# A change to a kernel

A Trainium2 kernel in raw Bass. Each change is traced through the code before it is run; then its result is given, and at the end why.

## The inputs

From the reference program:

~~~python
kernel_name = 'mk_seq_preln_d1_jaxref_r8_30cbd6'
_drawn_inputs = setup_inputs
def setup_inputs(seed: int=0):
    np.random.seed(seed)
    _w = jnp.asarray
    def _L0_attn_setup():
        import jax, jax.numpy as jnp
        import numpy as np
        DIM = 128
        B, N = (8, 512)
        EPS = 1e-06
        key = jax.random.key(seed)
        k1, k2, k3, k4 = jax.random.split(key, 4)
        x = jax.random.normal(k1, (B, N, DIM), dtype=jnp.float32)
        s = 1.0 / np.sqrt(DIM)
        W_qkv = jax.random.uniform(k2, (3 * DIM, DIM), jnp.float32, -s, s)
        W_out = jax.random.uniform(k3, (DIM, DIM), jnp.float32, -s, s)
        b_out = jax.random.uniform(k4, (DIM,), jnp.float32, -s, s)
        return {'x': x, 'W_qkv': W_qkv, 'W_out': W_out, 'b_out': b_out}
    _L0_attn_in = _L0_attn_setup()
    def _L0_ffn_setup():
        import math
        import jax, jax.numpy as jnp
        from jax import lax
        import numpy as np
        E = 16
        K = 2
        CF = 1.25
        key = jax.random.key(seed)
        k0, k1, k2, k3, k4 = jax.random.split(key, 5)
        B, S, D, H = (2, 256, 128, 128)
        scale = 0.02
        return {'x': jax.random.normal(k0, (B, S, D), dtype=jnp.float32), 'router_w': jax.random.normal(k1, (D, E), dtype=jnp.float32) * scale, 'gate_w': jax.random.normal(k2, (E, D, H), dtype=jnp.float32) * scale, 'up_w': jax.random.normal(k3, (E, D, H), dtype=jnp.float32) * scale, 'down_w': jax.random.normal(k4, (E, H, D), dtype=jnp.float32) * scale}
    _L0_ffn_in = _L0_ffn_setup()
    _d = {'L0_attn_x': _L0_attn_in['x'], 'L0_attn_W_qkv': _L0_attn_in['W_qkv'], 'L0_attn_W_out': _L0_attn_in['W_out'], 'L0_attn_b_out': _L0_attn_in['b_out'], 'L0_ffn_router_w': _L0_ffn_in['router_w'], 'L0_ffn_gate_w': _L0_ffn_in['gate_w'], 'L0_ffn_up_w': _L0_ffn_in['up_w'], 'L0_ffn_down_w': _L0_ffn_in['down_w']}
    _x0 = _d['L0_attn_x']
    _d['L0_attn_x'] = jax.random.normal(jax.random.fold_in(jax.random.key(seed), 1), (16, 256, 128), dtype=_x0.dtype)
    del _x0
    return _d
def setup_inputs(seed=0):
    import zlib
    import numpy as np
    out = dict(_drawn_inputs(seed))
    spreads = {}
    factors = {'L0_ffn_router_w': 8.0, 'L0_ffn_gate_w': 8.0, 'L0_ffn_up_w': 8.0, 'L0_ffn_down_w': 8.0}
    for name, (base, spread) in spreads.items():
        noise = np.random.default_rng([zlib.crc32(name.encode()), seed]).standard_normal(out[name].shape)
        drawn = base * np.exp(spread * noise) if base else spread * noise
        out[name] = jnp.asarray(drawn.astype(out[name].dtype))
    for name, factor in factors.items():
        out[name] = (out[name] * factor).astype(out[name].dtype)
    return out
~~~

## The kernel

This version passes the check below. Parts that the changes do not touch are left out, as marked.

~~~python
import concourse.bass as bass
from concourse import mybir
from concourse.alu_op_type import AluOpType as ALU
from contextlib import ExitStack
BLK = 128
def sizes(tokens, experts, choices):
    cap = -(-tokens * choices * 5 // (experts * 4))
    pitch = 2 * tokens
    rows = experts * pitch + BLK
    return cap, pitch, rows
def linear_attention_moe(nc, x, w_qkv, w_out, b_out, router_w, gate_w, up_w, down_w,
                         xbuf, y2, out):
# ... lines 13 to 16 left out
    P = 128
    NB, N, D = x.shape
    TB = N // P
    NT = NB * TB
    E = router_w.shape[1]
    K = 2
    NTOK = NB * N
    CAP, PITCH, _ = sizes(NTOK, E, K)
    SPARE = E * PITCH
    LEV = NTOK // BLK
# ... lines 27 to 32 stand in the diff
    PAIRS = U // 2
    STATIC = K * NTOK // BLK // U
    MINTURNS = STATIC + 1
    MAXN = K * NTOK // BLK + E
    XR, YR, WR = 8, 16, 8
# ... lines 38 to 46 stand in the diff
        def sem(name):
            return ctx.enter_context(nc.semaphore(name))
# ... lines 49 to 57 stand in the diff
        ident = sb("ident", [P, P])
        tri_f = sb("tri_f", [P, P])
        before = sb("before", [P, P], BF16)
        ones_bf = sb("ones_bf", [P, P], BF16)
        ln_eps = sb("ln_eps", [P, 1])
        warm = sb("warm", [P, 1])
        tok_i = sb("tok_i", [P, NT], I32)
# ... lines 65 to 69 left out
        base_bf = sb("base_bf", [P, TB, E], BF16)
        base_e = sb("base_e", [P, E])
        step_i = sb("step_i", [P, LEV], I32)
        step_f = sb("step_f", [P, LEV])
# ... lines 74 to 86 stand in the diff
        wraw = sb("wraw", [P, NT, K])
        under = sb("under", [P, HALF, K, E])
        kept = sb("kept", [P, NT, K])
        wts = sb("wts", [P, NT, K])
        st1 = sb("st1", [P, NT, 6])
# ... lines 92 to 112 stand in the diff
        active = sb("active", [P, LEV, E])
        ones_l = sb("ones_l", [P, LEV * E])
        cum = sb("cum", [P, LEV * E])
        rowv = sb("rowv", [P, LEV * E])
# ... lines 117 to 128 left out
        ye = sb("ye", [P, YR, D])
        dst = sb("dst", [P, YR], U32)
        yg = sb("yg", [P, NT, K, D])
        d_w, d_bias, d_ew = sem("d_w"), sem("d_bias"), sem("d_ew")
# ... lines 133 to 139 stand in the diff
        t_names = ("cnt_ps tail active cum blocks turns rowv match rowp rows_ps rows eblk tables "
                   "z ez esum rsum wraw rank_ps under kept wts").split()
        T = {n: sem("t_" + n) for n in t_names}
        d_tail = sem("d_tail")
# ... lines 144 to 148 left out
        d_yg = [sem(f"d_yg{g}") for g in range(NT // G)]
        f_sum, f_out = sem("f_sum"), sem("f_out")
        p_mul, p_sum, p_out = sem("p_mul"), sem("p_sum"), sem("p_out")
        d_out = sem("d_out")
        def need(eng, s, n):
            if n > 0:
                eng.wait_ge(s, n)
        block = ctx.enter_context(nc.Block())
# ... lines 157 to 172 stand in the diff
                at, engines=[eng.engine], min_val=0, max_val=last,
                skip_runtime_bounds_check_because="DVE makes the table from the experts' numbers and PITCH")[1]
        def turns_of(eng):
            return eng.value_load(turns_i[0:1, 0:1], min_val=0, max_val=-(-MAXN // U) - MINTURNS) + MINTURNS
# ... lines 177 to 189 left out
                step([(divmod(m - k, PAIRS) if 0 <= m - k < PAIRS * STATIC else None) for k in range(3)])
            with eng.Fori(STATIC, turns) as i:
                for m in range(PAIRS + 2):
                    step([((i, m - k) if 0 <= m - k < PAIRS else None) for k in range(3)])
# ... lines 194 to 208 stand in the diff
            sp.wait_ge(c_tail, 3)
            sp.dma_start(xbuf[SPARE:SPARE + BLK, :], tailrows[:, :]).then_inc(d_tail, 16)
            sp.wait_ge(T["tail"], 1)
            _, rows = nc.values_load_multi_w_load_instructions(
                tail_i[0:1, 0:E], engines=[sp.engine], min_val=0, max_val=SPARE - BLK,
                skip_runtime_bounds_check_because="an expert keeps NTOK rows at most of its PITCH")
            for r in rows:
                sp.dma_start(xbuf[bass.ds(r, BLK), :], tailrows[:, :]).then_inc(d_tail, 16)
            sp.wait_ge(T["rows"], 1)
            turns = turns_of(sp)
            first_rows = table_of(sp, row_i, 0, SPARE)
            sp.wait_ge(d_tail, 16 * (E + 1))
            sp.wait_ge(d_sc, 16 * NT * K)
            def load_turn(i, rows):
                for u in range(U):
                    if u % 2 == 0 and (not isinstance(i, int) or i > 0):
                        sp.wait_ge(B["xeT_ps"], pairs_to(sp, i, u // 2 + 1 - PAIRS))
                        held(sp, i)
                        sp.wait_ge(B["dst"], pairs_to(sp, i, u // 2 + 1 - PAIRS))
                        held(sp, i)
                    v = slot_of(i, u, XR)
                    sp.dma_start(xe[:, v, :], xbuf[bass.ds(rows[u], BLK), :]).then_inc(d_xe[v], 16)
            load_turn(0, first_rows)
            for i in range(1, STATIC):
                load_turn(i, table_of(sp, row_i, i, SPARE))
            with sp.Fori(STATIC, turns) as i:
                load_turn(i, table_of(sp, row_i, i, SPARE))
            sp.wait_ge(y_all, 1)
            for g in range(0, NT // G, 2):
                sp.dma_start(yg[:, G * g:G * g + G, :, :], y2_t[:, G * g:G * g + G, :, :]).then_inc(d_yg[g], 16)
# ... lines 239 to 245 stand in the diff
            nc.gpsimd.memset(zeros[:, :], 0.0).then_inc(c_pool, 1)
            nc.gpsimd.memset(ident[:, :], 0.0).then_inc(c_pool, 1)
            nc.gpsimd.memset(tri_f[:, :], 1.0).then_inc(c_pool, 1)
            nc.gpsimd.memset(tailrows[:, :], 0.0).then_inc(c_pool, 1)
            pool.wait_ge(c_pool, 4)
            nc.gpsimd.affine_select(out=ident[:, :], in_=ident[:, :], compare_op=ALU.not_equal, fill=1.0,
# ... lines 252 to 256 left out
            nc.gpsimd.iota(tok_i[:, :], pattern=[[K * P, NT]], base=0, channel_multiplier=K).then_inc(c_pool, 1)
# ... lines 258 to 261 left out
            nc.gpsimd.memset(tailrows[:, TOKEN:TOKEN + 1], float(K * NTOK)).then_inc(c_tail, 1)
            pool.wait_ge(c_tail, 2)
            pool.sem_inc(c_tail, 1)
# ... lines 265 to 270 stand in the diff
                    t, col = TB * g + c // K, (TB * g) * K + c
                    nc.gpsimd.indirect_dma_start(
                        out=xbuf, out_offset=bass.IndirectOffsetOnAxis(ap=slots[:, col:col + 1], axis=0),
                        in_=xf[:, t, :], in_offset=None,
                        bounds_check=last_row, oob_is_err=False).then_inc(d_sc, 16)
            for g in range(NB):
# ... lines 277 to 297 left out
                else:
                    pool.wait_ge(d_ye[v], 16 * (STATIC * U // YR))
            pool.sem_inc(y_all, 1)
# ... lines 301 to 373 stand in the diff
            turns = turns_of(act)
            def xeT_copy(i, p):
                act.wait_ge(B["xeT_ps"], pairs_to(act, i, p + 1))
                held(act, i)
                nc.scalar.activation(xeT[:, p % 2, :], banks[p % 2][:, 0:2 * P], ACT.Copy).then_inc(B["xeT"], 1)
            def silu(i, p):
                act.wait_ge(B["gu_ps"], pairs_to(act, i, p + 1))
                held(act, i)
                nc.scalar.activation(sg[:, p % 2, :], banks[2 + p % 2][:, 0:2 * P], ACT.Silu).then_inc(B["sg"], 1)
            def y_copy(i, p):
# ... lines 384 to 391 left out
                nc.scalar.activation(ye[:, v:v + 2, :], banks[4 + p % 2][:, 0:2 * D].rearrange("p (b d) -> p b d", b=2),
                                     ACT.Copy).then_inc(B["ye"], 1)
            def step(now):
                for stage, pair in zip((xeT_copy, silu, y_copy), now):
                    if pair is not None:
                        stage(*pair)
            in_turns(act, turns, step)
            act.wait_ge(y_all, 1)
            for g in range(1, NT // G, 2):
                act.dma_start(yg[:, G * g:G * g + G, :, :], y2_t[:, G * g:G * g + G, :, :]).then_inc(d_yg[g], 16)
            for j in range(NT):
                if of_pool(j):
                    act.wait_ge(d_yg[j // G], 16)
                    for k in range(K):
                        ins = nc.scalar.activation(yg[:, j, k, :], yg[:, j, k, :], ACT.Copy, scale=wts[:, j, k:k + 1])
                    ins.then_inc(p_mul, 1)
        @block.vector
        def _(dve):
            nc.vector.memset(ln_eps[:, :], LN_EPS).then_inc(c_dve, 1)
            nc.vector.memset(ones_bf[:, :], 1.0).then_inc(c_dve, 1)
            nc.vector.memset(vsb[:, :, :, 0], 1.0).then_inc(c_dve, 1)
            nc.vector.memset(seen[:, 0, :, :], 0.0).then_inc(c_dve, 1)
            nc.vector.memset(ew_sb[:, E, :], 0.0).then_inc(c_dve, 1)
            nc.vector.memset(ones_l[:, :], 1.0).then_inc(c_dve, 1)
            dve.wait_ge(c_pool, 12)
            nc.vector.tensor_copy(before[:, :], tri_f[:, :]).then_inc(c_dve, 1)
            nc.vector.tensor_copy(iota_e[:, :], iota_i[:, :]).then_inc(c_dve, 1)
            nc.vector.tensor_copy(base_bf[:, :, :], base_i[:, :, :]).then_inc(c_dve, 1)
            nc.vector.tensor_copy(base_e[:, :], base_i[:, 0, :]).then_inc(c_dve, 1)
            nc.vector.tensor_copy(xf[:, :, TOKEN], tok_i[:, :]).then_inc(c_dve, 1)
# ... lines 422 to 461 stand in the diff
            def zz_of(q):
                dve.wait_ge(S["den"], q + 1)
                nc.vector.reciprocal(zz[:, q % R, :], den[:, q % R, :]).then_inc(S["zz"], 1)
            def x1_of(q):
                dve.wait_ge(S["zz"], q + 1)
                dve.wait_ge(S["xb"], q + 1)
                for j in range(TB):
                    t = TB * q + j
                    ins = nc.vector.scalar_tensor_tensor(out=xa[:, t, :], in0=attention_sums(q)[:, j, 1:], scalar=zz[:, q % R, j:j + 1],
                                                         in1=xa[:, t, :], op0=ALU.mult, op1=ALU.add)
                ins.then_inc(S["x1"], 1)
# ... lines 473 to 479 stand in the diff
                for j in range(TB):
                    ins = nc.vector.bn_aggr(mv2[:, q % R, j, :], st2[:, q % R, j, :])
# ... lines 482 to 498 stand in the diff
                nc.vector.tensor_tensor(oh[:, tiles(q), :, :], iota_e[:, :].unsqueeze(1).unsqueeze(1).to_broadcast([P, TB, K, E]),
                                        tix[:, q % R, :, 0:K].unsqueeze(3).to_broadcast([P, TB, K, E]),
                                        ALU.is_equal).then_inc(S["oh"], 1)
            def tag_of(q):
                nc.vector.tensor_copy(xf[:, tiles(q), FIRST], tix[:, q % R, :, 0]).then_inc(S["tag"], 1)
            def seen_first(q):
                dve.wait_ge(S["oh"], q + 1)
                need(dve, S["s2"], q)
                nc.vector.tensor_tensor(seen[:, TB * q + 1, :, :], seen[:, TB * q, :, :], oh[:, TB * q, :, :], ALU.add).then_inc(S["s1"], 1)
            def seen_second(q):
                dve.wait_ge(S["s1"], q + 1)
                nc.vector.tensor_tensor(seen[:, TB * q + 2, :, :], seen[:, TB * q + 1, :, :], oh[:, TB * q + 1, :, :],
                                        ALU.add).then_inc(S["s2"], 1)
            def sel_of(q):
                dve.wait_ge(S["rank"], q + 1)
                rows = banks[7][:, 0:TB * E].rearrange("p (t e) -> p t e", t=TB)
                nc.vector.tensor_tensor(sel[:, q % R, :, :, :], rows.unsqueeze(2).to_broadcast([P, TB, K, E]), oh[:, tiles(q), :, :],
                                        ALU.mult).then_inc(S["sel"], 1)
            def slots_of(q):
                dve.wait_ge(S["sel"], q + 1)
# ... lines 519 to 535 stand in the diff
            cnt = banks[6][:, 0:E]
            nc.vector.tensor_tensor(tail_i[:, :], cnt, base_e[:, :], ALU.add).then_inc(T["tail"], 1)
            nc.vector.tensor_tensor(active[:, :, :], cnt.unsqueeze(1).to_broadcast([P, LEV, E]),
                                    step_f[:, :].unsqueeze(2).to_broadcast([P, LEV, E]), ALU.is_gt).then_inc(T["active"], 1)
            dve.wait_ge(T["active"], 1)
            nc.vector.tensor_tensor_scan(cum[:, :], ones_l[:, :], active[:, :, :].rearrange("p b e -> p (b e)"), 0.0,
                                         ALU.mult, ALU.add).then_inc(T["cum"], 1)
            nc.vector.tensor_tensor(lev(rowv), active[:, :, :], rowc[:, :, :], ALU.mult).then_inc(T["rowv"], 1)
# ... lines 544 to 546 left out
            nc.vector.scalar_tensor_tensor(out=match[:, :], in0=cum[:, :], scalar=place1[:, 0:1], in1=rowv[:, :],
                                           op0=ALU.is_equal, op1=ALU.mult).then_inc(T["match"], 1)
            dve.wait_ge(T["blocks"], 1)
# ... lines 550 to 556 stand in the diff
            nc.vector.tensor_scalar(eblk_i[:, :], banks[7][:, 0:P], float(SPARE), 1.0 / PITCH, ALU.add, ALU.mult).then_inc(T["eblk"], 1)
# ... lines 558 to 563 stand in the diff
            def weights_and_targets(i, p):
                if p == 0:
                    experts.clear()
# ... lines 567 to 574 left out
                for u in (2 * p, 2 * p + 1):
# ... lines 576 to 583 left out
                    ins = nc.vector.tensor_scalar(dst[:, w:w + 1], xe[:, r, FIRST:FIRST + 1], of_block, xe[:, r, TOKEN:TOKEN + 1],
                                                  ALU.not_equal, ALU.add)
                ins.then_inc(B["dst"], 1)
            def hidden(i, p):
                dve.wait_ge(B["sg"], pairs_to(dve, i, p + 1))
                held(dve, i)
                nc.vector.tensor_tensor(hT[:, p % 2, :], sg[:, p % 2, :], banks[2 + p % 2][:, 2 * P:4 * P], ALU.mult).then_inc(B["hT"], 1)
            def sums_of_choices():
                dve.wait_ge(T["ez"], 1)
                nc.vector.reduce_sum(esum[:, :], ez[:, :, 0:E], AX).then_inc(T["esum"], 1)
# ... lines 594 to 596 left out
            def raw_weights():
                dve.wait_ge(T["rsum"], 1)
                nc.vector.tensor_tensor(wraw[:, :, :], ez[:, :, E:E + K], rsum[:, :].unsqueeze(2).to_broadcast([P, NT, K]),
                                        ALU.mult).then_inc(T["wraw"], 1)
            def under_capacity(h):
                need(dve, T["kept"], h)
                dve.wait_ge(T["rank_ps"], h + 1)
                ranks = banks[6 + h][:, 0:HALF * K * E].rearrange("p (t k e) -> p t k e", t=HALF, k=K)
                nc.vector.scalar_tensor_tensor(out=under[:, :, :, :], in0=ranks, scalar=float(CAP),
                                               in1=oh[:, h * HALF:(h + 1) * HALF, :, :], op0=ALU.is_lt,
                                               op1=ALU.mult).then_inc(T["under"], 1)
# ... lines 608 to 610 left out
            def weights():
                dve.wait_ge(T["wraw"], 1)
                dve.wait_ge(T["kept"], 2)
                nc.vector.tensor_tensor(wts[:, :, :], wraw[:, :, :], kept[:, :, :], ALU.mult).then_inc(T["wts"], 1)
# ... lines 615 to 639 left out
            mine = [j for j in range(NT) if not of_pool(j)]
            dve.wait_ge(T["wts"], 1)
            for n in range(0, len(mine), 2):
                for j in mine[n:n + 2]:
                    dve.wait_ge(d_yg[j // G], 16)
# ... lines 645 to 649 left out
        def _(pe):
            mm = nc.tensor.matmul
            pe.wait_ge(c_pool, 1)
# ... lines 653 to 665 stand in the diff
                ins.then_inc(S[name], 1)
# ... lines 667 to 709 stand in the diff
                r = banks[7][:, 0:TB * E].rearrange("p (t e) -> p t e", t=TB)
                mm(r, ones_bf[0:1, :], base_bf[0:1, :, :], start=True, stop=False)
                for k in range(K):
                    mm(r, ones_bf[:, :], seen[:, tiles(q), k, :], start=False, stop=False)
# ... lines 714 to 722 stand in the diff
            ins.then_inc(T["cnt_ps"], 1)
            pe.wait_ge(S["sel"], NB)
            pe.wait_ge(T["rowp"], 1)
            mm(banks[7][:, 0:P], rowp[:, 0:1].to_broadcast([P, P]), ident[:, :], start=True, stop=True).then_inc(T["rows_ps"], 1)
            pe.wait_ge(S["x1"], NB)
            def ranks_by_choice(h):
# ... lines 729 to 732 left out
                r = banks[6 + h][:, 0:HALF * K * E]
                t = slice(h * HALF, (h + 1) * HALF)
                mm(r, before[:, :], oh[:, t, :, :].rearrange("p t k e -> p (t k e)"), start=True, stop=False)
                mm(r, ones_bf[:, :], seen[:, t, :, :].rearrange("p t k e -> p (t k e)"), start=False, stop=True).then_inc(T["rank_ps"], 1)
# ... lines 737 to 739 left out
            def transposed(i, p):
# ... lines 741 to 747 left out
                for u in (0, 1):
                    v = slot_of(i, 2 * p + u, XR)
                    ins = nc.tensor.transpose(banks[p % 2][:, u * P:(u + 1) * P], xe[:, v, 0:D], ident[:, :])
                ins.then_inc(B["xeT_ps"], 1)
            def gate_up(i, p):
# ... lines 753 to 759 left out
                for u in (0, 1):
                    for c in range(2):
                        ins = mm(banks[2 + p % 2][:, (2 * c + u) * P:(2 * c + u + 1) * P],
# ... lines 763 to 765 left out
            def down(i, p):
# ... lines 767 to 771 left out
                for u in (0, 1):
                    ins = mm(banks[4 + p % 2][:, u * D:(u + 1) * D], hT[:, p % 2, u * P:(u + 1) * P],
                             ew[:, slot_of(i, 2 * p + u, WR), 2 * D:], start=True, stop=True)
                ins.then_inc(B["y_ps"], 1)
            def step(now):
                for stage, pair in zip((transposed, gate_up, down), now):
                    if pair is not None:
                        stage(*pair)
# ... lines 780 to 784 left out
def kernel(**inputs):
# ... lines 786 to 796 left out
    D = inputs['L0_attn_x'].shape[-1]
    E, K = inputs['L0_ffn_router_w'].shape[1], 2
    T = inputs['L0_attn_x'].shape[0] * inputs['L0_attn_x'].shape[1]
    _, _, rows = sizes(T, E, K)
    xbuf = nc.dram_tensor("expert_rows", (rows, D + 2), f32).ap()
    y2 = nc.dram_tensor("expert_results", (K * T, D), f32).ap()
# ... lines 803 to 806 left out
~~~

## The check

Each version is built for the chip and then run in the instruction-level simulator with its race detector on. The run must end, and the outputs must be finite and agree with the reference within bounds. A version can fail by a data race, a semaphore race, a deadlock, NaN or inf, wrong values, a read of memory that it has not written, or a refusal by the build. The simulator fills memory that was never written with NaN and refuses most reads of bytes that still belong to an earlier tile.

## Change 1, to the kernel above

~~~diff
--- before.py
+++ after.py
@@ -27,6 +27,9 @@
     W = D + 2
     FIRST, TOKEN = D, D + 1
     R = 4
+    XNR = 8
+    DE = D + E
+    VC = D + 2 * E
     ATT_EPS, LN_EPS = 1e-6, 1e-5
     WAKE = 10
     U = 8
@@ -38,9 +41,7 @@
     HALF = NT // 2
     G = 4
     CHUNKS = (0, 1, 4, 10, 16)
-    EARLY_STATS = {0: (2, 3, 4), 1: (5, 6, 7, 8, 9), 2: (10, 11, 12), 3: (13, 14, 15)}
-    LOGS = {0: 1, 2: 2, 4: 3}
-    OFFSETS = {0: 1, 3: 2, 5: 3}
+    GROUPS = (0, 1, 4, 7, 10, 13, 16)
     with ExitStack() as ctx:
         def sb(name, shape, dt=F32):
             return ctx.enter_context(nc.sbuf_tensor(name, shape, dt))
@@ -49,9 +50,11 @@
         banks = [ctx.enter_context(nc.psum_tensor(f"bank{i}", [P, 512], F32)) for i in range(8)]
         wqkv_sb = sb("wqkv_sb", [P, 3, D])
         wout_sb = sb("wout_sb", [P, D])
-        wall = sb("wall", [P, 3, D])
-        woT = sb("woT", [P, D])
-        bias_bc = sb("bias_bc", [P, D])
+        wall = sb("wall", [P, 2 * D + VC])
+        woT = sb("woT", [P, DE])
+        bias_bc = sb("bias_bc", [P, DE])
+        bias_col = sb("bias_col", [P, 1])
+        center = sb("center", [P, P])
         rw_sb = sb("rw_sb", [P, E])
         ew_sb = sb("ew_sb", [P, E + 1, 3 * D])
         zeros = sb("zeros", [P, D])
@@ -74,13 +77,13 @@
         rowc_i = sb("rowc_i", [P, LEV, E], I32)
         rowc = sb("rowc", [P, LEV, E])
         tailrows = sb("tailrows", [P, W])
-        xs = sb("xs", [P, NT, D])
-        xa = sb("xa", [P, NT, D])
+        xs = sb("xs", [P, NT, DE])
+        xa = sb("xa", [P, NT, DE])
         xf = sb("xf", [P, NT, W])
         slots = sb("slots", [P, NT * K], U32)
         oh = sb("oh", [P, NT, K, E], BF16)
         seen = sb("seen", [P, NT + 1, K, E], BF16)
-        lgt = sb("lgt", [P, NT, E + 8])
+        top8 = sb("top8", [P, NT, 8])
         ez = sb("ez", [P, NT, E + K])
         esum = sb("esum", [P, NT])
         rsum = sb("rsum", [P, NT])
@@ -92,21 +95,21 @@
         mv1 = sb("mv1", [P, NT, 2])
         lv1 = sb("lv1", [P, NT])
         rs1 = sb("rs1", [P, NT])
+        sd1 = sb("sd1", [P, NT])
         nb1 = sb("nb1", [P, NT])
         st2 = sb("st2", [P, R, TB, 6])
         mv2 = sb("mv2", [P, R, TB, 2])
         lv2 = sb("lv2", [P, R, TB])
-        rs2 = sb("rs2", [P, R, TB])
+        rs2 = sb("rs2", [P, NT])
         nb2 = sb("nb2", [P, R, TB])
-        xn = sb("xn", [P, R, TB, D])
+        xn = sb("xn", [P, XNR, TB, D])
         xnT = sb("xnT", [P, R, N])
         ksb = sb("ksb", [P, R, TB, D])
         qsb = sb("qsb", [P, R, N])
-        vsb = sb("vsb", [P, R, TB, D + 1])
-        ms = sb("ms", [P, R, D + 1])
+        vsb = sb("vsb", [P, R, TB, DE + 1])
+        ms = sb("ms", [P, R, DE + 1])
         den = sb("den", [P, R, TB])
         zz = sb("zz", [P, R, TB])
-        xfT = sb("xfT", [P, R, N])
         tix = sb("tix", [P, R, TB, 8], U32)
         sel = sb("sel", [P, R, TB, K, E])
         tail_i = sb("tail_i", [P, E], I32)
@@ -133,7 +136,7 @@
         d_x = [sem(f"d_x{i}") for i in range(4)]
         c_pool, c_dve, c_tail = sem("c_pool"), sem("c_dve"), sem("c_tail")
         c_w, c_wc = sem("c_w"), sem("c_wc")
-        names = ("st1 ag1 ln1 rs1 nb1 xb xn T cT KV Q k v q M ms O den zz x1 st2 ag2 ln2 rs2 nb2 xf T2 cT2 R lg mx ix oh tag "
+        names = ("st1 ag1 ln1 rs1 sd1 nb1 xb xn T cT K V Q k v lx q M ms O den zz x1 st2 ag2 ln2 rs2 nb2 xf mx ix oh tag "
                  "s1 s2 rank sel slots").split()
         S = {n: sem("a_" + n) for n in names}
         d_sc = sem("d_sc")
@@ -157,16 +160,14 @@
         x_t = x.rearrange("b (t p) d -> p (b t) d", p=P)
         y2_t = y2.rearrange("(t p k) d -> p t k d", p=P, k=K)
         out_t = out.rearrange("b (t p) d -> p (b t) d", p=P)
-        def run(steps, order):
-            for s in steps:
-                for stage, lag in order:
-                    if 0 <= s - lag < NB:
-                        stage(s - lag)
-        STEPS = range(0, NB + 5)
+        def at(stage, q):
+            if 0 <= q < NB:
+                stage(q)
+        STEPS = range(0, NB + 2)
         def tiles(q):
             return slice(TB * q, TB * q + TB)
-        def chunk_of(q):
-            return next(c for c in range(4) if q < CHUNKS[c + 1])
+        def group_of(q):
+            return next(c for c in range(len(GROUPS) - 1) if q < GROUPS[c + 1])
         def table_of(eng, tab, i, last):
             at = tab[0:1, U * i:U * i + U] if isinstance(i, int) else tab[0:1, bass.ds(U * i, U)]
             return nc.values_load_multi_w_load_instructions(
@@ -194,15 +195,15 @@
         def of_pool(j):
             return j % G == G - 1
         def add_choice(k, j, signal):
-            nc.vector.scalar_tensor_tensor(out=xa[:, j, :], in0=yg[:, j, k, :], scalar=wts[:, j, k:k + 1], in1=xa[:, j, :],
+            nc.vector.scalar_tensor_tensor(out=xa[:, j, 0:D], in0=yg[:, j, k, :], scalar=wts[:, j, k:k + 1], in1=xa[:, j, 0:D],
                                            op0=ALU.mult, op1=ALU.add).then_inc(signal, 1)
         @block.sync
         def _(sp):
             for c in range(4):
-                at = slice(TB * CHUNKS[c], TB * CHUNKS[c + 1])
-                sp.dma_start(xs[:, at, :], x_t[:, at, :]).then_inc(d_x[c], 16)
+                some = slice(TB * CHUNKS[c], TB * CHUNKS[c + 1])
+                sp.dma_start(xs[:, some, 0:D], x_t[:, some, :]).then_inc(d_x[c], 16)
                 if c == 0:
-                    sp.dma_start(bias_bc[:, :], b_out.rearrange("(a d) -> a d", a=1).to_broadcast([P, D])).then_inc(d_bias, 16)
+                    sp.dma_start(bias_bc[:, 0:D], b_out.rearrange("(a d) -> a d", a=1).to_broadcast([P, D])).then_inc(d_bias, 16)
             sp.dma_start(ew_sb[:, 0:E, 0:D], gate_w.rearrange("e d h -> d e h")).then_inc(d_ew, 16)
             sp.dma_start(ew_sb[:, 0:E, D:2 * D], up_w.rearrange("e d h -> d e h")).then_inc(d_ew, 16)
             sp.dma_start(ew_sb[:, 0:E, 2 * D:], down_w.rearrange("e h d -> h e d")).then_inc(d_ew, 16)
@@ -239,7 +240,7 @@
             for g in range(NT // G):
                 sp.wait_ge(f_out, (G - 1) * (g + 1))
                 sp.wait_ge(p_out, g + 1)
-                sp.dma_start(out_t[:, G * g:G * g + G, :], xa[:, G * g:G * g + G, :]).then_inc(d_out, 16)
+                sp.dma_start(out_t[:, G * g:G * g + G, :], xa[:, G * g:G * g + G, 0:D]).then_inc(d_out, 16)
             sp.wait_ge(d_out, 16 * (NT // G))
         @block.gpsimd
         def _(pool):
@@ -265,6 +266,7 @@
             last_row = pool.to_reg(SPARE - 1)
             last_result = pool.to_reg(K * NTOK - 1)
             def scatter_rows(g):
+                pool.wait_ge(S["xf"], g + 1)
                 pool.wait_ge(S["tag"], g + 1)
                 pool.wait_ge(S["slots"], g + 1)
                 for c in range(TB * K):
@@ -301,73 +303,100 @@
             mine = [j for j in range(NT) if of_pool(j)]
             for n, j in enumerate(mine):
                 pool.wait_ge(p_mul, n + 1)
-                nc.gpsimd.tensor_tensor(xa[:, j, :], yg[:, j, 0, :], xa[:, j, :], ALU.add).then_inc(p_sum, 1)
+                nc.gpsimd.tensor_tensor(xa[:, j, 0:D], yg[:, j, 0, :], xa[:, j, 0:D], ALU.add).then_inc(p_sum, 1)
                 pool.wait_ge(p_sum, n + 1)
-                nc.gpsimd.tensor_tensor(xa[:, j, :], yg[:, j, 1, :], xa[:, j, :], ALU.add).then_inc(p_out, 1)
+                nc.gpsimd.tensor_tensor(xa[:, j, 0:D], yg[:, j, 1, :], xa[:, j, 0:D], ALU.add).then_inc(p_out, 1)
         @block.scalar
         def _(act):
+            act.dma_start(rw_sb[:, :], router_w).then_inc(d_w, 16)
             act.dma_start(wqkv_sb[:, :, :], w_qkv.rearrange("(c p) d -> p c d", p=P)).then_inc(d_w, 16)
             act.dma_start(wout_sb[:, :], w_out).then_inc(d_w, 16)
-            act.dma_start(rw_sb[:, :], router_w).then_inc(d_w, 16)
+            act.dma_start(bias_col[:, :], b_out.rearrange("(p a) -> p a", a=1)).then_inc(d_w, 16)
             nc.scalar.preload_act_table_set("natural_log_exp_and_others")
-            act.wait_ge(c_dve, 11)
+            act.wait_ge(c_dve, 1)
             def first_deviations(c):
-                at = slice(TB * CHUNKS[c], TB * CHUNKS[c + 1])
-                act.wait_ge(S["ag1"], CHUNKS[c + 1])
-                nc.scalar.activation(lv1[:, at], mv1[:, at, 1], ACT.Ln, bias=ln_eps[:, :]).then_inc(S["ln1"], 1)
+                some = slice(TB * GROUPS[c], TB * GROUPS[c + 1])
+                act.wait_ge(S["ag1"], GROUPS[c + 1])
+                nc.scalar.activation(lv1[:, some], mv1[:, some, 1], ACT.Ln, bias=ln_eps[:, :]).then_inc(S["ln1"], 1)
                 act.wait_ge(S["ln1"], c + 1)
-                nc.scalar.activation(rs1[:, at], lv1[:, at], ACT.Exp, scale=-0.5).then_inc(S["rs1"], 1)
+                nc.scalar.activation(rs1[:, some], lv1[:, some], ACT.Exp, scale=-0.5).then_inc(S["rs1"], 1)
+                nc.scalar.activation(sd1[:, some], lv1[:, some], ACT.Exp, scale=0.5).then_inc(S["sd1"], 1)
             def cast(name, src, q, dst_ap, psum):
                 act.wait_ge(S[src], q + 1)
                 nc.scalar.activation(dst_ap, psum, ACT.Copy).then_inc(S[name], 1)
             def xn_of(q):
-                act.wait_ge(S["nb1"], chunk_of(q) + 1)
-                need(act, S["T"], q - R + 1)
+                act.wait_ge(S["nb1"], group_of(q) + 1)
+                need(act, S["T"], q - XNR + 1)
                 for j in range(TB):
                     t = TB * q + j
-                    ins = nc.scalar.activation(xn[:, q % R, j, :], xs[:, t, :], ACT.Identity,
+                    ins = nc.scalar.activation(xn[:, q % XNR, j, :], xs[:, t, 0:D], ACT.Identity,
                                                bias=nb1[:, t:t + 1], scale=rs1[:, t:t + 1])
                 ins.then_inc(S["xn"], 1)
             def xnT_copy(q):
                 cast("cT", "T", q, xnT[:, q % R, :], banks[0][:, 0:N])
-            def more_deviations(q):
-                if q in LOGS:
-                    first_deviations(LOGS[q])
+            def values(q):
+                return banks[2][:, 0:TB * VC].rearrange("p (t c) -> p t c", t=TB)
             def v_copy(q):
-                act.wait_ge(S["k"], q + 1)
-                nc.scalar.activation(vsb[:, q % R, :, 1:], banks[2][:, :].rearrange("p (t c d) -> p t c d", t=TB, c=2)[:, :, 1, :],
-                                     ACT.Copy).then_inc(S["v"], 1)
+                need(act, S["M"], q - R + 1)
+                cast("v", "V", q, vsb[:, q % R, :, 1:], values(q)[:, :, 0:DE])
+            def x_logits(q):
+                act.wait_ge(S["sd1"], group_of(q) + 1)
+                for j in range(TB):
+                    t = TB * q + j
+                    ins = nc.scalar.activation(xs[:, t, D:], values(q)[:, j, DE:], ACT.Copy, scale=sd1[:, t:t + 1])
+                ins.then_inc(S["lx"], 1)
             def m_copy(q):
-                cast("ms", "M", q, ms[:, q % R, :], banks[4][:, 0:D + 1])
+                cast("ms", "M", q, ms[:, q % R, :], banks[4][:, 0:DE + 1])
             def log_of(q):
                 act.wait_ge(S["ag2"], q + 1)
                 nc.scalar.activation(lv2[:, q % R, :], mv2[:, q % R, :, 1], ACT.Ln, bias=ln_eps[:, :]).then_inc(S["ln2"], 1)
             def deviations_of(q):
                 act.wait_ge(S["ln2"], q + 1)
-                nc.scalar.activation(rs2[:, q % R, :], lv2[:, q % R, :], ACT.Exp, scale=-0.5).then_inc(S["rs2"], 1)
+                nc.scalar.activation(rs2[:, tiles(q)], lv2[:, q % R, :], ACT.Exp, scale=-0.5).then_inc(S["rs2"], 1)
             def xf_of(q):
                 act.wait_ge(S["nb2"], q + 1)
                 for j in range(TB):
                     t = TB * q + j
-                    ins = nc.scalar.activation(xf[:, t, 0:D], xa[:, t, :], ACT.Identity,
-                                               bias=nb2[:, q % R, j:j + 1], scale=rs2[:, q % R, j:j + 1])
+                    ins = nc.scalar.activation(xf[:, t, 0:D], xa[:, t, 0:D], ACT.Identity,
+                                               bias=nb2[:, q % R, j:j + 1], scale=rs2[:, t:t + 1])
                 ins.then_inc(S["xf"], 1)
-            def xfT_copy(q):
-                cast("cT2", "T2", q, xfT[:, q % R, :], banks[1][:, 0:N])
-            def logits_copy(q):
-                cast("lg", "R", q, lgt[:, tiles(q), 0:E], banks[6][:, 0:TB * E].rearrange("p (t e) -> p t e", t=TB))
+            LOGS = {(0, "cT"): 1, (1, "rs2"): 2, (5, "v"): 3, (6, "ln2"): 4, (7, "ln2"): 5}
+            AHEAD = {(0, "lx"): 1, (0, "ms"): 2, (2, "lx"): 3, (2, "xf"): 4, (3, "rs2"): 5, (5, "cT"): 6, (6, "cT"): 7, (7, "xf"): 8,
+                     (8, "lx"): 9, (8, "ms"): 10, (9, "xf"): 11, (10, "cT"): 12, (11, "ln2"): 13, (13, "cT"): 14, (14, "rs2"): 15}
+            def in_between(s, after):
+                if (s, after) in LOGS:
+                    first_deviations(LOGS[s, after])
+                if (s, after) in AHEAD:
+                    xn_of(AHEAD[s, after])
             first_deviations(0)
+            xn_of(0)
             act.wait_ge(c_w, 1)
-            nc.scalar.activation(woT[:, :], banks[7][:, 2 * D:3 * D], ACT.Copy).then_inc(c_wc, 1)
-            nc.scalar.activation(wall[:, 0:2, :], banks[7][:, 0:2 * D].rearrange("p (c d) -> p c d", c=2), ACT.Copy).then_inc(c_wc, 1)
-            run([0], [(xn_of, 0)])
+            nc.scalar.activation(wall[:, D + 2 * D + E:], banks[6][:, 0:E], ACT.Copy).then_inc(c_wc, 1)
+            nc.scalar.activation(woT[:, 0:D], banks[7][:, 2 * D:3 * D], ACT.Copy).then_inc(c_wc, 1)
+            nc.scalar.activation(wall[:, 0:2 * D], banks[7][:, 0:2 * D], ACT.Copy).then_inc(c_wc, 1)
             act.wait_ge(c_w, 2)
-            nc.scalar.activation(wall[:, 2, :], banks[6][:, 0:D], ACT.Copy).then_inc(c_wc, 1)
-            order = [(m_copy, 1), (logits_copy, 3), (log_of, 2), (xnT_copy, 0), (more_deviations, 0), (deviations_of, 2), (xf_of, 2),
-                     (v_copy, 0), (xfT_copy, 2)]
-            run([0], order)
-            run(STEPS[1:], [(xn_of, 0)] + order)
-            act.wait_ge(T["z"], 1)
+            nc.scalar.activation(woT[:, D:], banks[6][:, E:2 * E], ACT.Copy).then_inc(c_wc, 1)
+            nc.scalar.activation(bias_bc[:, D:], banks[6][:, 2 * E:3 * E], ACT.Copy).then_inc(c_wc, 1)
+            xnT_copy(0)
+            act.wait_ge(c_w, 3)
+            nc.scalar.activation(wall[:, 2 * D:2 * D + DE], banks[5][:, 0:DE], ACT.Copy).then_inc(c_wc, 1)
+            for s in STEPS:
+                at(v_copy, s - 1)
+                in_between(s, "v")
+                if s > 0:
+                    at(xnT_copy, s)
+                in_between(s, "cT")
+                at(x_logits, s - 1)
+                in_between(s, "lx")
+                at(log_of, s - 2)
+                in_between(s, "ln2")
+                at(deviations_of, s - 2)
+                in_between(s, "rs2")
+                at(m_copy, s - 1)
+                in_between(s, "ms")
+                at(xf_of, s - 2)
+                in_between(s, "xf")
+            act.wait_ge(T["z"], 2)
             nc.scalar.activation(ez[:, :, :], ez[:, :, :], ACT.Exp).then_inc(T["ez"], 1)
             nc.scalar.activation(warm[:, :], ln_eps[:, :], ACT.Silu)
             act.wait_ge(T["tables"], 1)
@@ -422,40 +451,40 @@
             nc.vector.tensor_copy(place1[:, :], part_i[:, :]).then_inc(c_dve, 1)
             nc.vector.tensor_copy(step_f[:, :], step_i[:, :]).then_inc(c_dve, 1)
             nc.vector.tensor_copy(rowc[:, :, :], rowc_i[:, :, :]).then_inc(c_dve, 1)
-            dve.wait_ge(c_dve, 14)
+            nc.vector.tensor_scalar(center[:, :], ident[:, :], -1.0 / D, None, ALU.add).then_inc(c_dve, 1)
+            dve.wait_ge(c_dve, 15)
             def first_moments(q):
                 if q in CHUNKS:
                     dve.wait_ge(d_x[CHUNKS.index(q)], 16)
                 for t in range(TB * q, TB * q + TB):
-                    ins = nc.vector.bn_stats(st1[:, t, :], xs[:, t, :])
+                    ins = nc.vector.bn_stats(st1[:, t, :], xs[:, t, 0:D])
                 ins.then_inc(S["st1"], 1)
                 dve.wait_ge(S["st1"], q + 1)
                 for t in range(TB * q, TB * q + TB):
                     ins = nc.vector.bn_aggr(mv1[:, t, :], st1[:, t, :])
                 ins.then_inc(S["ag1"], 1)
             def first_offsets(c):
-                at = slice(TB * CHUNKS[c], TB * CHUNKS[c + 1])
+                some = slice(TB * GROUPS[c], TB * GROUPS[c + 1])
                 dve.wait_ge(S["rs1"], c + 1)
-                nc.vector.scalar_tensor_tensor(out=nb1[:, at], in0=mv1[:, at, 0], scalar=-1.0, in1=rs1[:, at],
+                nc.vector.scalar_tensor_tensor(out=nb1[:, some], in0=mv1[:, some, 0], scalar=-1.0, in1=rs1[:, some],
                                                op0=ALU.mult, op1=ALU.mult).then_inc(S["nb1"], 1)
             def add_bias(q):
                 if q == 0:
                     dve.wait_ge(d_bias, 16)
-                if q in CHUNKS:
-                    dve.wait_ge(d_x[CHUNKS.index(q)], 16)
+                    dve.wait_ge(c_wc, 5)
+                dve.wait_ge(S["lx"], q + 1)
                 nc.vector.tensor_tensor(xa[:, tiles(q), :], xs[:, tiles(q), :],
-                                        bias_bc[:, :].unsqueeze(1).to_broadcast([P, TB, D]), ALU.add).then_inc(S["xb"], 1)
+                                        bias_bc[:, :].unsqueeze(1).to_broadcast([P, TB, DE]), ALU.add).then_inc(S["xb"], 1)
             def k_of(q):
-                dve.wait_ge(S["KV"], q + 1)
+                dve.wait_ge(S["K"], q + 1)
                 need(dve, S["M"], q - R + 1)
-                kps = banks[2][:, :].rearrange("p (t c d) -> p t c d", t=TB, c=2)[:, :, 0, :]
-                nc.vector.tensor_scalar(ksb[:, q % R, :, :], kps, 0.0, ATT_EPS, ALU.max, ALU.add).then_inc(S["k"], 1)
+                nc.vector.tensor_scalar(ksb[:, q % R, :, :], banks[1][:, 0:TB * D].rearrange("p (t d) -> p t d", t=TB), 0.0, ATT_EPS, ALU.max, ALU.add).then_inc(S["k"], 1)
             def q_of(q):
                 dve.wait_ge(S["Q"], q + 1)
                 need(dve, S["O"], q - R + 1)
                 nc.vector.tensor_scalar(qsb[:, q % R, :], banks[3][:, 0:N], 0.0, ATT_EPS, ALU.max, ALU.add).then_inc(S["q"], 1)
             def attention_sums(q):
-                return banks[5][:, 0:TB * (D + 1)].rearrange("p (t d) -> p t d", t=TB)
+                return banks[5][:, 0:TB * (DE + 1)].rearrange("p (t d) -> p t d", t=TB)
             def den_of(q):
                 dve.wait_ge(S["O"], q + 1)
                 nc.vector.tensor_scalar(den[:, q % R, :], attention_sums(q)[:, :, 0], ATT_EPS, None, ALU.add).then_inc(S["den"], 1)
@@ -473,7 +502,7 @@
             def st2_of(q):
                 dve.wait_ge(S["x1"], q + 1)
                 for j in range(TB):
-                    ins = nc.vector.bn_stats(st2[:, q % R, j, :], xa[:, TB * q + j, :])
+                    ins = nc.vector.bn_stats(st2[:, q % R, j, :], xa[:, TB * q + j, 0:D])
                 ins.then_inc(S["st2"], 1)
             def ag2_of(q):
                 dve.wait_ge(S["st2"], q + 1)
@@ -482,17 +511,17 @@
                 ins.then_inc(S["ag2"], 1)
             def nb2_of(q):
                 dve.wait_ge(S["rs2"], q + 1)
-                nc.vector.scalar_tensor_tensor(out=nb2[:, q % R, :], in0=mv2[:, q % R, :, 0], scalar=-1.0, in1=rs2[:, q % R, :],
+                nc.vector.scalar_tensor_tensor(out=nb2[:, q % R, :], in0=mv2[:, q % R, :, 0], scalar=-1.0, in1=rs2[:, tiles(q)],
                                                op0=ALU.mult, op1=ALU.mult).then_inc(S["nb2"], 1)
             def top_of(q):
-                dve.wait_ge(S["lg"], q + 1)
+                dve.wait_ge(S["x1"], q + 1)
                 for t in range(TB * q, TB * q + TB):
-                    ins = nc.vector.max(lgt[:, t, E:E + 8], lgt[:, t, 0:E])
+                    ins = nc.vector.max(top8[:, t, :], xa[:, t, D:])
                 ins.then_inc(S["mx"], 1)
             def index_of(q):
                 dve.wait_ge(S["mx"], q + 1)
                 for j in range(TB):
-                    ins = nc.vector.max_index(tix[:, q % R, j, :], lgt[:, TB * q + j, E:E + 8], lgt[:, TB * q + j, 0:E])
+                    ins = nc.vector.max_index(tix[:, q % R, j, :], top8[:, TB * q + j, :], xa[:, TB * q + j, D:])
                 ins.then_inc(S["ix"], 1)
             def onehot_of(q):
                 dve.wait_ge(S["ix"], q + 1)
@@ -519,17 +548,44 @@
                 with nc.allow_low_precision(reason="one row number below 2**24 and zeros: the sum is a whole number"):
                     nc.vector.reduce_sum(slots[:, TB * K * q:TB * K * (q + 1)],
                                          sel[:, q % R, :, :, :].rearrange("p t k e -> p (t k) e"), AX).then_inc(S["slots"], 1)
+            STATS = {(0, "den"): (1, 2), (0, "x1"): (3,), (0, "s1"): (4,), (1, "den"): (5,), (1, "x1"): (6,), (1, "st2"): (7,), (1, "ix"): (8,),
+                     (3, "den"): (9,), (3, "s1"): (10,), (4, "den"): (11,), (4, "slots"): (12,), (6, "den"): (13,), (6, "s1"): (14,),
+                     (7, "x1"): (15,)}
+            OFFSETS = {(0, "q"): 1, (1, "xb"): 2, (5, "ix"): 3, (8, "ix"): 4, (8, "sel"): 5}
+            def in_between(s, after):
+                for q in STATS.get((s, after), ()):
+                    first_moments(q)
+                if (s, after) in OFFSETS:
+                    first_offsets(OFFSETS[s, after])
             first_moments(0)
-            first_moments(1)
             first_offsets(0)
-            order = [(st2_of, 2), (slots_of, 4), (ag2_of, 2), (top_of, 3), (index_of, 3), (nb2_of, 2), (den_of, 1), (onehot_of, 3),
-                     (tag_of, 3), (zz_of, 1), (seen_first, 3), (seen_second, 3), (add_bias, 0), (k_of, 0), (q_of, 0), (x1_of, 1), (sel_of, 3)]
             for s in STEPS:
-                for q in EARLY_STATS.get(s, ()):
-                    first_moments(q)
-                if s in OFFSETS:
-                    first_offsets(OFFSETS[s])
-                run([s], order)
+                at(den_of, s - 2)
+                in_between(s, "den")
+                at(zz_of, s - 2)
+                at(x1_of, s - 2)
+                in_between(s, "x1")
+                at(k_of, s - 1)
+                at(st2_of, s - 2)
+                in_between(s, "st2")
+                at(top_of, s - 2)
+                at(ag2_of, s - 2)
+                at(index_of, s - 2)
+                in_between(s, "ix")
+                at(onehot_of, s - 2)
+                at(seen_first, s - 2)
+                in_between(s, "s1")
+                at(nb2_of, s - 2)
+                at(add_bias, s - 1)
+                in_between(s, "xb")
+                at(q_of, s)
+                in_between(s, "q")
+                at(sel_of, s - 2)
+                in_between(s, "sel")
+                at(tag_of, s - 2)
+                at(seen_second, s - 2)
+                at(slots_of, s - 2)
+                in_between(s, "slots")
             def lev(t):
                 return t[:, :].rearrange("p (b e) -> p b e", b=LEV)
             dve.wait_ge(T["cnt_ps"], 1)
@@ -550,7 +606,8 @@
             nc.vector.tensor_scalar(turns_i[:, :], blocks[:, :], 1.0 / U, 0.5 - 0.5 / U - MINTURNS, ALU.mult, ALU.add).then_inc(T["turns"], 1)
             dve.wait_ge(T["match"], 1)
             nc.vector.reduce_sum(rowp[:, :], match[:, :], AX).then_inc(T["rowp"], 1)
-            nc.vector.tensor_tensor(ez[:, :, :], lgt[:, :, 0:E + K], lgt[:, :, E:E + 1].to_broadcast([P, NT, E + K]),
+            nc.vector.tensor_tensor(ez[:, :, 0:E], xa[:, :, D:], top8[:, :, 0:1].to_broadcast([P, NT, E]), ALU.subtract)
+            nc.vector.tensor_tensor(ez[:, :, E:], top8[:, :, 0:K], top8[:, :, 0:1].to_broadcast([P, NT, K]),
                                     ALU.subtract).then_inc(T["z"], 1)
             dve.wait_ge(T["rows_ps"], 1)
             nc.vector.tensor_scalar(row_i[:, :], banks[7][0:1, 0:P], float(SPARE), None, ALU.add).then_inc(T["rows"], 1)
@@ -558,6 +615,8 @@
             dve.wait_ge(T["eblk"], 1)
             dve.wait_ge(T["turns"], 1)
             nc.vector.tensor_copy(eblk[:, :], eblk_i[:, :]).then_inc(T["tables"], 1)
+            dve.wait_ge(T["z"], 1)
+            nc.vector.tensor_tensor(ez[:, :, :], ez[:, :, :], rs2[:, :].unsqueeze(2).to_broadcast([P, NT, E + K]), ALU.mult).then_inc(T["z"], 1)
             dve.wait_ge(T["tables"], 1)
             turns = turns_of(dve)
             dve.wait_ge(d_ew, 48)
@@ -653,13 +712,15 @@
             for _ in range(WAKE):
                 mm(banks[5][:, 0:D], zeros[:, :], zeros[:, :], start=True, stop=True)
             pe.wait_ge(c_pool, 12)
-            pe.wait_ge(d_w, 48)
+            pe.wait_ge(d_w, 64)
+            pe.wait_ge(c_dve, 15)
+            mm(banks[6][:, 0:E], center[:, :], rw_sb[:, :], start=True, stop=True)
             nc.tensor.transpose(banks[7][:, 2 * D:3 * D], wout_sb[:, :], ident[:, :])
             nc.tensor.transpose(banks[7][:, D:2 * D], wqkv_sb[:, 1, :], ident[:, :])
             nc.tensor.transpose(banks[7][:, 0:D], wqkv_sb[:, 0, :], ident[:, :]).then_inc(c_w, 1)
             pe.wait_ge(c_wc, 1)
-            mm(banks[6][:, 0:D], wqkv_sb[:, 2, :], woT[:, :], start=True, stop=True).then_inc(c_w, 1)
-            pe.wait_ge(c_dve, 14)
+            mm(banks[6][:, E:2 * E], wout_sb[:, :], wall[:, 3 * D + E:], start=True, stop=True)
+            mm(banks[6][:, 2 * E:3 * E], bias_col[:, 0:1].to_broadcast([P, P]), wall[:, 3 * D + E:], start=True, stop=True).then_inc(c_w, 1)
             def transposes(bank, src, name):
                 for j in range(TB):
                     ins = nc.tensor.transpose(banks[bank][:, j * P:(j + 1) * P], src(j), ident[:, :])
@@ -667,43 +728,41 @@
             def xn_transposed(q):
                 pe.wait_ge(S["xn"], q + 1)
                 need(pe, S["cT"], q)
-                transposes(0, lambda j: xn[:, q % R, j, :], "T")
-            def kv_of(q):
+                transposes(0, lambda j: xn[:, q % XNR, j, :], "T")
+            def k_of(q):
                 if q == 0:
                     pe.wait_ge(c_wc, 3)
+                need(pe, S["k"], q)
+                for j in range(TB):
+                    ins = mm(banks[1][:, j * D:(j + 1) * D], xnT[:, q % R, j * P:(j + 1) * P], wall[:, D:2 * D], start=True, stop=True)
+                ins.then_inc(S["K"], 1)
+            def v_of(q):
+                if q == 0:
+                    pe.wait_ge(c_wc, 6)
+                need(pe, S["v"], q)
+                need(pe, S["lx"], q)
+                for j in range(TB):
+                    ins = mm(banks[2][:, j * VC:(j + 1) * VC], xnT[:, q % R, j * P:(j + 1) * P], wall[:, 2 * D:], start=True, stop=True)
+                ins.then_inc(S["V"], 1)
+            def q_of(q):
                 pe.wait_ge(S["cT"], q + 1)
-                need(pe, S["v"], q)
-                for j in range(TB):
-                    ins = mm(banks[2][:, j * 2 * D:(j + 1) * 2 * D], xnT[:, q % R, j * P:(j + 1) * P],
-                             wall[:, 1:3, :].rearrange("p c d -> p (c d)"), start=True, stop=True)
-                ins.then_inc(S["KV"], 1)
-            def q_of(q):
                 need(pe, S["q"], q)
-                mm(banks[3][:, 0:N], wall[:, 0, :], xnT[:, q % R, :], start=True, stop=True).then_inc(S["Q"], 1)
+                mm(banks[3][:, 0:N], wall[:, 0:D], xnT[:, q % R, :], start=True, stop=True).then_inc(S["Q"], 1)
             def m_of(q):
+                pe.wait_ge(S["k"], q + 1)
                 pe.wait_ge(S["v"], q + 1)
                 need(pe, S["ms"], q)
                 for j in range(TB):
-                    ins = mm(banks[4][:, 0:D + 1], ksb[:, q % R, j, :], vsb[:, q % R, j, :], start=(j == 0), stop=(j == TB - 1))
+                    ins = mm(banks[4][:, 0:DE + 1], ksb[:, q % R, j, :], vsb[:, q % R, j, :], start=(j == 0), stop=(j == TB - 1))
                 ins.then_inc(S["M"], 1)
             def o_of(q):
                 pe.wait_ge(S["ms"], q + 1)
                 pe.wait_ge(S["q"], q + 1)
                 need(pe, S["x1"], q)
                 for j in range(TB):
-                    ins = mm(banks[5][:, j * (D + 1):(j + 1) * (D + 1)], qsb[:, q % R, j * P:(j + 1) * P], ms[:, q % R, :],
+                    ins = mm(banks[5][:, j * (DE + 1):(j + 1) * (DE + 1)], qsb[:, q % R, j * P:(j + 1) * P], ms[:, q % R, :],
                              start=True, stop=True)
                 ins.then_inc(S["O"], 1)
-            def xf_transposed(q):
-                pe.wait_ge(S["xf"], q + 1)
-                need(pe, S["cT2"], q)
-                transposes(1, lambda j: xf[:, TB * q + j, 0:D], "T2")
-            def logits_of(q):
-                pe.wait_ge(S["cT2"], q + 1)
-                need(pe, S["lg"], q)
-                for j in range(TB):
-                    ins = mm(banks[6][:, j * E:(j + 1) * E], xfT[:, q % R, j * P:(j + 1) * P], rw_sb[:, :], start=True, stop=True)
-                ins.then_inc(S["R"], 1)
             def rank_of(q):
                 pe.wait_ge(S["s1"], q + 1)
                 need(pe, S["sel"], q)
@@ -714,9 +773,19 @@
                 for k in range(K):
                     ins = mm(r, before[:, :], oh[:, tiles(q), k, :], start=False, stop=(k == K - 1))
                 ins.then_inc(S["rank"], 1)
-            run(STEPS, [(logits_of, 3), (xn_transposed, 0), (o_of, 1), (kv_of, 0), (q_of, 0), (xf_transposed, 2), (rank_of, 3),
-                        (m_of, 0)])
-            pe.wait_ge(S["lg"], NB)
+            xn_transposed(0)
+            pe.wait_ge(c_wc, 4)
+            mm(banks[5][:, 0:DE], wqkv_sb[:, 2, :], woT[:, :], start=True, stop=True).then_inc(c_w, 1)
+            for s in STEPS:
+                if s > 0:
+                    at(xn_transposed, s)
+                at(m_of, s - 1)
+                at(q_of, s)
+                at(rank_of, s - 2)
+                at(o_of, s - 1)
+                at(k_of, s)
+                at(v_of, s)
+            pe.wait_ge(S["lx"], NB)
             pe.wait_ge(S["s2"], NB)
             for k in range(K):
                 ins = mm(banks[6][:, 0:E], ones_bf[:, :], seen[:, NT, k, :], start=(k == 0), stop=(k == K - 1))
~~~

### Trace

1. Hunks in order.
- Constants: XNR=8, DE=144, VC=160, GROUPS.
- Tiles: wall [P,416], woT, bias_bc, xs, xa widened to DE; new bias_col, center, top8, sd1; rs2 [P,32]; xn 8 slots; vsb, ms 145 wide; xfT, lgt gone.
- Semaphores K, V, lx, sd1 added; KV, T2, cT2, R, lg removed; `at`, STEPS 0..17.
- SP and Pool slices become 0:D; scatter_rows waits on xf.
- ACT: four weight DMAs on d_w, `c_dve` wait 1, six c_wc copies, x_logits, new order.
- DVE: center, add_bias, k_of from bank 1, top_of on xa[:, t, D:], new order, ez scaled by rs2.
- PE: router folds in bank 6, K in bank 1, V in bank 2, value fold in bank 5, new order.

2. Shapes. Bank 2 holds 2·160=320 columns, bank 5 holds 290, bank 4 holds 145, all under 512. `wall[:, 3*D+E:]` is 400:416; `wall[:, 2*D:2*D+DE]` is 256:400; v_of reads 256:416, all written. The stride-0 stationary `bias_col` is an SBUF fp32 read whose partitions come from dim 0, the same form as `rowp[:, 0:1].to_broadcast`.

3. Algebra. center = I − J/D, so rw' = center·rw. Then (x1−μ)·rw = x1·rw'. The columns of rw' sum to zero, so x·rw' = sd1·(xn·rw'), which x_logits forms. The attention and bias parts come from woT[:, D:] and bias_bc[:, D:]. rs2 is positive, so the top-8 order holds, and the scale is applied to ez later. Values agree.

4. Setup waits. ACT's first activation needs ln_eps, c_dve 1. d_w reaches 64 after four DMAs. c_dve: 6 memsets, 5 copies, 3 copies, center = 15. c_wc order: 1 wall tail, 2 woT[0:D], 3 wall[0:256], 4 woT[D:], 5 bias_bc[D:], 6 wall[256:400]. PE writes bank 6 after c_wc 1, and ACT's read of bank 6 is complete by then. The value fold waits 4, v_of(0) waits 6, add_bias waits 5. PE q_of(0) reads wall[0:D] after the wait for 4. o_of(0) overwrites bank 5 after v_of(0)'s wait for 6. rank_of(0) writes bank 7 after the wait for 4, which covers copies 2 and 3. The count matmul in bank 6 follows 6. All ordered.

5. Bank 2: does x_logits read it unordered? It has no wait on V, but v_copy(q) earlier on ACT waits `V>=q+1`, and the ACT queue is strict FIFO. v_of(q+1) needs v≥q+1 and lx≥q+1. Closed. `sd1>=group+1` orders the same-engine scale read.

6. xnT slot reuse: xnT_copy(q) waits T≥q+1. PE issues xn_transposed(q) after k_of and v_of(q−4), and matmuls complete in program order, so that increment covers them. xn slots: need T≥q−7. ms slot: m_copy(q) waits M≥q+1, issued in step q+1, after o_of(q−4). vsb: need M≥q−3.

7. den, zz, mv2, lv2, nb2, tix rings. den_of(q) comes after x1_of(q−4), which waited zz. ag2_of(q) overwrites mv2 of q−4, read by log_of(q−4) and nb2_of(q−4); DVE waited rs2≥q−3, which follows ln2, and later nb2 increments are seen through xf chains. nb2_of(q) overwrites the slot xf_of(q−4) reads: it waits rs2≥q+1, from deviations_of(q), three steps after xf_of(q−4) on ACT, FIFO completion. lv2 likewise. tix(q) against onehot and tag of q−4: same engine, with later waits on st2, mx. tag_of reads tix after onehot_of's `ix` wait. Closed.

8. xa: top_of reads after x1≥q+1; x1_of waits xb. xf_of(q) reads xa[0:D] via nb2, behind x1. The later add_choice writes follow y_all, behind scatter, behind the new xf wait, which replaces the removed xf→T2→lg→tag chain. xs[:, t, D:] is written by ACT and read after lx. xs[0:D] for add_bias is ordered through lx, V, xn, nb1, stats, d_x.

9. Deadlock, first steps. DVE: moments 0, offsets 0 (rs1 1, from ACT first_deviations(0)). DVE s0: moments 1,2,3,4, then q_of(0) needs Q(0): PE s0 q_of needs cT 1, given by xnT_copy(0) before the c_w 3 wait. PE: xn_transposed(0), wait c_wc 4, fold. Fine. ACT s0: first_deviations(1) needs ag1≥4, present; DVE offsets(1) after q. xn_of(1), xn_of(2) need nb1≥2, met. PE s0 k_of, v_of(0) run.
s1: PE T(1); m_of(0) needs k(0) (DVE s1, after moments 5,6) and v(0) (ACT first). q_of(1) needs cT 2. o_of(0) needs ms(0). ACT s1: v, cT(1), lx(0), then first_deviations(2) needs ag1≥7, i.e. moments 6, DVE s1 early. m_copy(0). DVE s1: add_bias(0) needs lx 1, offsets(2) needs rs1 3, q_of(1). PE v_of(1) needs lx 1. No cycle.

10. General step s. DVE den(s−2) needs O(s−2), PE step s−1. k_of(s−1) from PE step s−1. nb2(s−2) needs ACT deviations, which need ag2, earlier in the DVE step; ACT reaches it after cT(s), which needs T(s), first on PE, needing xn(s). PE m_of(s−1) needs k, early on DVE. rank_of(s−2) needs s1, before nb2. q_of(s) precedes rank on PE. o_of(s−1) needs m_copy, after ACT's deviations and the in-between items; need x1≥s−1 is met in DVE step s. ACT xf(s−2) needs nb2. sel needs rank. Acyclic.

11. In-between items. xn(q) must precede cT(q) on ACT: 3 at s2, 4 s2, 5 s3, 6 s5, 7 s6, 8 s7, 9 and 10 s8, 11 s9, 12 s10, 13 s11, 14 s13, 15 s14; all ahead. xn 4–6 need nb1≥3, DVE s1. xn 7 (s6) needs nb1≥4: offsets(3) at DVE (5,"ix") waits rs1 4, from ACT (5,"v"), needing ag1≥10, moments 9 at s3; v(4) comes from PE s4. first_deviations(4) at (6,"ln2") needs ag1≥13, moments 12 at s4. first_deviations(5) at (7,"ln2") needs 16: moments 15 at DVE (7,"x1"), reachable before ACT's later work. xn 10 at ACT (8,"ms") needs nb1≥5: DVE (8,"ix") needs only den(6), k(7), ag2 and rs1 5. Met. offsets(5) at (8,"sel") needs rs1 6, done; xn 13 at s11. Moments run 0..15 in order, so `st1>=q+1` counts; d_x waits fall at 0,1,4,10. sd1 for x_logits(q) at step q+1: group 3 (q=7) at s5, group 4 s6, group 5 s7.

12. Same-engine hazards. lv1: the Exp pair follows the ln1 wait. The first ez subtract has no increment; the second writes disjoint columns and increments z, and DVE completes in order, so `z>=1` covers both. ACT waits z 2. rs2 is known through nb2's waits; top8 and xa through mx and x1. seen_second(q) waits s1; rank_of(q) reads seen rows 2q, 2q+1, not 2q+2. The ranks in banks 6 and 7 keep left-out waits; ez's read of xa precedes T["tables"] and the later xa writes.

13. Space grows by about 4 KiB for xs and xa, 4 KiB for xn, less 4 KiB xfT and 3 KiB lgt; small.

14. Weighing. No certain fault found. The riskiest accesses are x_logits' read of bank 2, closed by v_copy's `V` wait and `need(pe, S["lx"], q)`, and the unsignalled ez subtract, closed by the next instruction's z increment. A race report on these same-engine chains is the residual risk. The forecast is a pass.

Verdict before the run: it passes the check (chance of passing: 66 in 100).

### Result

The version passed the check. It also gave the right result on a Trainium2 chip.

## Why change 1 passed

A near version failed with a data race:

~~~text
PsumBankConflict: PSUM bank conflict (core 0): Activation READ(bank12) and the earlier DVE READ(bank12) both use PSUM bank 1, partitions 0-31, and nothing orders them: the earlier instruction is DVE instruction #47 and engine Activation is only synchronized with DVE instructions through #38.
Prior Instruction I-1959 : DVE TensorScalarPtr wait:S[a_KV]>=1 out=[dt.float32@ksb_set:[[1024, 128], [1, 256]]] in=[dt.float32@bank12_set:[[1024, 128], [512, 2], [1, 128]], 0, 0.000001] op0=AluOpType.max reverse0=False op1=AluOpType.add reverse1=False apply_transpose=False is_tensor_scalar_addr=False is_scalar_tensor_tensor=False is_tensor_tensor_scan=False negate_second_output=False  update:S[a_k]++1
[cut]
~~~

From that version to this one (the hunks that bear on the fault; 2 others are left out):

~~~diff
--- before.py
+++ after.py
@@ -48,11 +48,8 @@
         def sem(name):
             return ctx.enter_context(nc.semaphore(name))
-        bank0 = ctx.enter_context(nc.psum_tensor("bank0", [P, 512], F32))
-        kvb = ctx.enter_context(nc.psum_tensor("bank12", [P, TB, 512], F32))
-        banks = [bank0, kvb[:, 0, :], kvb[:, 1, :]]
-        banks += [ctx.enter_context(nc.psum_tensor(f"bank{i}", [P, 512], F32)) for i in range(3, 8)]
+        banks = [ctx.enter_context(nc.psum_tensor(f"bank{i}", [P, 512], F32)) for i in range(8)]
         wqkv_sb = sb("wqkv_sb", [P, 3, D])
         wout_sb = sb("wout_sb", [P, D])
-        wall = sb("wall", [P, D + KVC])
+        wall = sb("wall", [P, 2 * D + VC])
         woT = sb("woT", [P, DE])
         bias_bc = sb("bias_bc", [P, DE])
@@ -338,12 +335,14 @@
             def xnT_copy(q):
                 cast("cT", "T", q, xnT[:, q % R, :], banks[0][:, 0:N])
+            def values(q):
+                return banks[2][:, 0:TB * VC].rearrange("p (t c) -> p t c", t=TB)
             def v_copy(q):
                 need(act, S["M"], q - R + 1)
-                cast("v", "KV", q, vsb[:, q % R, :, 1:], kvb[:, :, D:D + DE])
+                cast("v", "V", q, vsb[:, q % R, :, 1:], values(q)[:, :, 0:DE])
             def x_logits(q):
                 act.wait_ge(S["sd1"], group_of(q) + 1)
                 for j in range(TB):
                     t = TB * q + j
-                    ins = nc.scalar.activation(xs[:, t, D:], kvb[:, j, D + DE:KVC], ACT.Copy, scale=sd1[:, t:t + 1])
+                    ins = nc.scalar.activation(xs[:, t, D:], values(q)[:, j, DE:], ACT.Copy, scale=sd1[:, t:t + 1])
                 ins.then_inc(S["lx"], 1)
             def m_copy(q):
@@ -478,7 +477,7 @@
                                         bias_bc[:, :].unsqueeze(1).to_broadcast([P, TB, DE]), ALU.add).then_inc(S["xb"], 1)
             def k_of(q):
-                dve.wait_ge(S["KV"], q + 1)
+                dve.wait_ge(S["K"], q + 1)
                 need(dve, S["M"], q - R + 1)
-                nc.vector.tensor_scalar(ksb[:, q % R, :, :], kvb[:, :, 0:D], 0.0, ATT_EPS, ALU.max, ALU.add).then_inc(S["k"], 1)
+                nc.vector.tensor_scalar(ksb[:, q % R, :, :], banks[1][:, 0:TB * D].rearrange("p (t d) -> p t d", t=TB), 0.0, ATT_EPS, ALU.max, ALU.add).then_inc(S["k"], 1)
             def q_of(q):
                 dve.wait_ge(S["Q"], q + 1)
@@ -731,13 +730,19 @@
                 need(pe, S["cT"], q)
                 transposes(0, lambda j: xn[:, q % XNR, j, :], "T")
-            def kv_of(q):
+            def k_of(q):
+                if q == 0:
+                    pe.wait_ge(c_wc, 3)
+                need(pe, S["k"], q)
+                for j in range(TB):
+                    ins = mm(banks[1][:, j * D:(j + 1) * D], xnT[:, q % R, j * P:(j + 1) * P], wall[:, D:2 * D], start=True, stop=True)
+                ins.then_inc(S["K"], 1)
+            def v_of(q):
                 if q == 0:
                     pe.wait_ge(c_wc, 6)
-                need(pe, S["k"], q)
                 need(pe, S["v"], q)
                 need(pe, S["lx"], q)
                 for j in range(TB):
-                    ins = mm(kvb[:, j, 0:KVC], xnT[:, q % R, j * P:(j + 1) * P], wall[:, D:], start=True, stop=True)
-                ins.then_inc(S["KV"], 1)
+                    ins = mm(banks[2][:, j * VC:(j + 1) * VC], xnT[:, q % R, j * P:(j + 1) * P], wall[:, 2 * D:], start=True, stop=True)
+                ins.then_inc(S["V"], 1)
             def q_of(q):
                 pe.wait_ge(S["cT"], q + 1)
@@ -779,5 +784,6 @@
                 at(rank_of, s - 2)
                 at(o_of, s - 1)
-                at(kv_of, s)
+                at(k_of, s)
+                at(v_of, s)
             pe.wait_ge(S["lx"], NB)
             pe.wait_ge(S["s2"], NB)
~~~

The place most open to a fault is the K/V evacuation, where DVE takes the keys and ACT takes the values and logit columns at about the same time. The Trainium skill (PSUM — Partial Sum Buffer) states that two engines on one bank × quadrant collide, read against read and on disjoint columns included.

The near version wrote both into `kvb[:, j, 0:KVC]`. DVE read `kvb[:, :, 0:D]` after `S["KV"]`. ACT's `v_copy` read `kvb[:, :, D:D + DE]` after the same semaphore, with no wait on `S["k"]`. The message names the DVE instruction (`wait:S[a_KV]>=1`, output `ksb`, update `a_k`) and an Activation read of bank 1, likely `v_copy(0)`. Message and skill page agree.

The kernel before the change also shared a bank, but its `v_copy` began with `act.wait_ge(S["k"], q + 1)`; the change drops that wait.

This version separates the readers. PE's `k_of` writes `banks[1][:, j * D:(j + 1) * D]`, and in the attention steps only DVE's `k_of` reads it. `v_of` writes `banks[2]`, which in those steps is read by `v_copy` and `x_logits`, both on ACT. Refills are held by `need(pe, S["k"], q)` for bank 1 and by `need(pe, S["v"], q)` with `need(pe, S["lx"], q)` for bank 2. The run on the chip gave the right result.

The trace in hindsight. Step 5 closed bank 2, but no step noted the dropped `act.wait_ge(S["k"], q + 1)` or tested bank 1. Step 1 lists "K in bank 1, V in bank 2", but no step says that this split is what keeps the DVE and ACT reads apart.

Step 7 is false in "three steps after xf_of(q−4)": `xf_of(q−4)` runs at step q−2 and `deviations_of(q)` at step q+2, four steps later. The order holds.

Step 4's c_dve count (the wait for 14 becomes 15) and c_wc order recount correctly. Step 12's rank waits and step 8's chain through `y_all` rested partly on left-out lines. The pass settles the doubts on the unsignalled `ez` subtract and `x_logits` for the checker.

To carry over. When a change moves matmul outputs between PSUM banks or removes a wait before an evacuation, list for each bank every engine that reads it. ACT and DVE reading the same bank × quadrant need a semaphore between them or separate banks, even on disjoint columns.
